# Cross-attention, attention across the batch, and top-two routed experts, with residuals

A Trainium2 kernel in Tile, and a series of changes to it. Each change is traced through the code, then its result is given.

The kernel runs masked cross-attention of `x` over `ctxT`, then an attention along the batch axis, then routes each token to two of eight experts. The first part is a Python-unrolled loop over steps `T`, into which `Plan.spread` mixes smaller pieces of work, while `half` generators carry the batch attention and the routing forward. Routed rows are scattered by `nc.gpsimd.indirect_dma_start` into the DRAM tile `table`, loaded back in 39 tiles of 128 rows, and passed through `expert_x`, `expert_up`, `expert_h` and `expert_down` by the `PIECES` loop; `final` then adds both gated expert results to `xt` and stores them. Tile orders accesses to SBUF and PSUM tiles, and `after` adds explicit waits for the DRAM rows.

## The inputs

The reference program's inputs, by name, type and shape:

~~~text
x: float32 [4, 512, 256]
ctx_1024: float32 [4, 1024, 256]
mask_BxS2_ik0: int32 [4, 1024]
L0_xattn_w_q: float32 [256, 256]
L0_xattn_w_k: float32 [256, 256]
L0_xattn_w_v: float32 [256, 256]
L0_xattn_w_o: float32 [256, 256]
L0_ffn_ln1_weight: float32 [256]
L0_ffn_ln1_bias: float32 [256]
L0_ffn_ln2_weight: float32 [256]
L0_ffn_ln2_bias: float32 [256]
L0_ffn_qkv_weight: float32 [384, 256]
L0_ffn_proj_weight: float32 [256, 256]
L0_ffn_router_weight: float32 [8, 256]
L0_ffn_moe_w1: float32 [8, 256, 512]
L0_ffn_moe_w2: float32 [8, 512, 256]
~~~

## The kernel

This version passes the check below. Parts that the changes do not touch are left out, as marked.

~~~python
from contextlib import ExitStack
import concourse.bass as bass
import concourse.tile as tile
from concourse import mybir
from concourse._compat import with_exitstack
F32 = mybir.dt.float32
I32 = mybir.dt.int32
AF = mybir.ActivationFunctionType
ALU = mybir.AluOpType
AX = mybir.AxisListType
PSUM = bass.MemoryType.PSUM
ENGINE = mybir.EngineType
P = 128
B, S, SK, D = 4, 512, 1024, 256
H, DK, KVH, REP = 16, 16, 4, 4
E, F = 8, 512
NQT = S // P
NKC = SK // P
NC = H // 4
KC = D // P
M = B * NC
EPS = 1e-5
SCALE = 0.25
MASKED = -40000.0
AHEAD = 10
PAIRED = 8 * M - AHEAD
VRING = 12
KRING = 3
ROW = D + E + 1
TOKENS = B * S
FAR = 1.0e6
FIRST, SECOND, TILES, EARLY_ALL = 9, 17, 39, 14
SHARED = 2 * E * KC * F + FIRST * ROW + 2 * D + 2 * S + 3 * D
LISTS = (FIRST, SECOND - FIRST, TILES - SECOND)
ORDERED = {ENGINE.PE, ENGINE.Activation, ENGINE.DVE, ENGINE.Pool, ENGINE.SP}
C_ROPE = 0
C_FOLD = C_ROPE + SK
C_ID = C_FOLD + P
C_DEN = C_ID + P
C_SPREAD = C_DEN + NC * H
C_KROWS = C_SPREAD + NC * P
C_QROW = C_KROWS + P
C_MAXROW = C_QROW + P
C_RANK = C_MAXROW + P
C_END = C_RANK + E
class Plan:
    VECTOR = 2.0
    def __init__(self):
        self.pieces = []
    def add(
        self, cost, first, last, f, *args, behind=None, lag=1, also=None, vector=0, slack=0
    ):
        waits = [(n, l) for n, l in ((behind, lag), (also, 1)) if n is not None]
        self.pieces.append([cost, first, last, f, args, waits, None, vector, slack])
        return len(self.pieces) - 1
    def chain(self, first, last, pieces, behind=None, other=()):
        slack = last - first - sum(p[1] for p in pieces)
        at = first
        chain = []
        for n, (cost, lag, vector, f, args) in enumerate(pieces):
            at += lag
            behind = self.add(
                cost,
                at,
                at + max(slack * (n + 1) // len(pieces), 0),
                f,
                *args,
                behind=behind,
                lag=lag,
                also=other[min(n + 3, len(other) - 1)] if other else None,
                vector=vector,
            )
            chain.append(behind)
        return chain
    def spread(self, start, end):
        steps = {T: [] for T in range(start, end)}
        left = sorted(range(len(self.pieces)), key=lambda n: (self.pieces[n][2], n))
        for T in range(start, end):
            rate, total = 0.0, 0.0
            for n in left:
# ... lines 81 to 83 left out
            for n in list(left):
                cost, first, last, f, args, waits, _, vector, _ = self.pieces[n]
                done = [(self.pieces[k][6], lag) for k, lag in waits]
                if first > T or not all(d is not None and d + lag <= T for d, lag in done):
                    continue
                if last > T and cost and taken and taken + cost / 2 > rate:
                    continue
                if last > T and vector and taken_vector + vector > self.VECTOR:
                    continue
                self.pieces[n][6] = T
                left.remove(n)
                taken += cost
                taken_vector += vector
        assert not left, [self.pieces[n] for n in left]
        self.level(start, end)
        for n in sorted(range(len(self.pieces)), key=lambda n: (self.pieces[n][2], n)):
            steps[self.pieces[n][6]].append(tuple(self.pieces[n][3:5]))
        return steps
    @staticmethod
    def length(T, cost, vector):
        if T < 0:
            return 0.1 * (cost + vector)
        own, vectors = (3.3, 2.5) if T < PAIRED else (2.2, 0.0)
        tensor = max(own + cost, 4.0 + 0.2 * cost if T < PAIRED else 0.0)
        late = max(vectors + vector - tensor, 0.0)
        return tensor + 0.7 * late + 0.1 * cost**2 + 0.05 * vector**2
    def level(self, start, end):
        cost, vector = dict.fromkeys(range(start, end), 0.0), dict.fromkeys(range(start, end), 0.0)
        follow = {n: [] for n in range(len(self.pieces))}
        for n, piece in enumerate(self.pieces):
            cost[piece[6]] += piece[0]
            vector[piece[6]] += piece[7]
            for k, lag in piece[5]:
                follow[k].append((n, lag))
        def change(T, sign, piece):
            c, v = sign * piece[0], sign * piece[7]
            return self.length(T, cost[T] + c, vector[T] + v) - self.length(T, cost[T], vector[T])
        moved = True
        while moved:
            moved = False
            for n, piece in enumerate(self.pieces):
                at = piece[6]
                low = max([piece[1], start] + [self.pieces[k][6] + lag for k, lag in piece[5]])
                high = min([piece[2] + piece[8], end - 1] + [self.pieces[k][6] - lag for k, lag in follow[n]])
                gain = -change(at, -1, piece)
                for T in range(low, high + 1):
                    if T != at and change(T, 1, piece) < gain - 0.01:
                        gain, piece[6] = change(T, 1, piece), T
                if piece[6] != at:
                    moved = True
                    for T, sign in ((at, -1), (piece[6], 1)):
                        cost[T] += sign * piece[0]
                        vector[T] += sign * piece[7]
@with_exitstack
def kernel_body(
    ctx: ExitStack,
    tc: tile.TileContext,
    x: bass.AP,
    ctxT: bass.AP,
    mask: bass.AP,
    wq: bass.AP,
    wk: bass.AP,
    wv: bass.AP,
# ... lines 147 to 158 left out
):
    nc = tc.nc
    keep = ctx.enter_context(tc.tile_pool(name="keep", bufs=1))
    k2 = ctx.enter_context(tc.tile_pool(name="k2", bufs=2))
    k3 = ctx.enter_context(tc.tile_pool(name="k3", bufs=3))
    psw = ctx.enter_context(tc.tile_pool(name="psw", bufs=4, space=PSUM))
    pss = ctx.enter_context(tc.tile_pool(name="pss", bufs=3, space=PSUM))
    pso = ctx.enter_context(tc.tile_pool(name="pso", bufs=1, space=PSUM))
    ahead = [False]
    def bank(name, maxima=False):
        if ahead[0] and not maxima:
            return pss.tile([P, 512], F32, tag="s", name=name)
        return psw.tile([P, 512], F32, tag="w", name=name)
    ident = keep.tile([P, P], F32, name="ident")
    rank = keep.tile([P, E], F32, name="rank")
    xt = keep.tile([P, B, NQT, D], F32, name="xt")
    wo_sb = keep.tile([P, KC, D], F32, name="wo_sb")
    qkv_sb = keep.tile([P, KC, 384], F32, name="qkv_sb")
    proj_sb = keep.tile([P, KC, D], F32, name="proj_sb")
    router_sb = keep.tile([P, KC, E], F32, name="router_sb")
    ln_sb = keep.tile([P, 4, KC], F32, name="ln_sb")
    power = keep.tile([P, 1], F32, name="power")
    shared = keep.tile([P, SHARED], F32, name="shared")
    given = [0]
    def part(n, size):
        at = [given[0] + size * i for i in range(n)]
        given[0] += n * size
        return [shared[:, a : a + size] for a in at]
    WEIGHTS = E * KC * F
    SLOT = H * 2 * DK
# ... lines 189 to 206 left out
    def turn(ring):
        n = turns[id(ring)] = turns.get(id(ring), -1) + 1
        return ring[n % len(ring)]
    nc.gpsimd.memset(power, -0.5)
    def power_of(v, n, tag, name):
        r = k2.tile([P, n], F32, tag=f"r{tag}", name=f"r{name}")
        nc.gpsimd.tensor_tensor(r, v, power.to_broadcast([P, n]), ALU.pow)
        return r
    def newton(v, r, n, tag, name):
        s = k2.tile([P, n], F32, tag=f"s{tag}", name=f"s{name}")
        nc.vector.scalar_tensor_tensor(s, v, -0.5, r, ALU.mult, ALU.mult)
        nc.vector.tensor_tensor(s, s, r, ALU.mult)
        nc.vector.scalar_tensor_tensor(r, s, 1.5, r, ALU.add, ALU.mult)
    def statistics(src, n, tag, name):
        st = k2.tile([P, n, 6], F32, tag=f"st{tag}", name=f"st{name}")
        mv = k2.tile([P, n, 2], F32, tag=f"mv{tag}", name=f"mv{name}")
        for i in range(n):
            nc.vector.bn_stats(st[:, i, :], src(i))
            nc.vector.bn_aggr(mv[:, i, :], st[:, i, :])
        return mv
    def transposed(dst, src, name, weight=None):
        ps = bank(name)
        for c in range(KC):
            for i in range(2):
# ... lines 231 to 233 left out
                )
        if weight is None:
            nc.scalar.copy(dst.rearrange("p c m -> p (c m)"), ps)
        else:
            for c in range(KC):
                nc.scalar.activation(
                    dst[:, c, :],
                    ps[:, 2 * c * P : 2 * (c + 1) * P],
                    AF.Identity,
                    bias=ln_sb[:, weight + 1, c : c + 1],
                    scale=ln_sb[:, weight, c : c + 1],
                )
    def wide(name, tag="wide", bufs=2):
        return k2.tile([P, KC, 2 * P], F32, tag=tag, name=name, bufs=bufs)
    def numbers(name, pattern, base, per_partition=0):
        n = 1
        for _, count in pattern:
            n *= count
        i = k2.tile([P, 64], I32, tag="numbers", name=f"{name}_i", bufs=1)
        nc.gpsimd.iota(i[:, 0:n], pattern=pattern, base=base, channel_multiplier=per_partition)
        f = keep.tile([P, n], F32, name=name)
        nc.gpsimd.tensor_copy(f, i[:, 0:n])
        return f
    table = tc.dram_tile([E * TOKENS, ROW], F32, name="table")
    given_rows = tc.dram_tile([2 * TOKENS, D], F32, name="given_rows")
    filled, scattered, returned = [], [], []
    gate = keep.tile([P, B, NQT, 2], F32, name="gate")
    named = {}
    def prepare():
        named["token"] = numbers("token", [[P, B * NQT]], TOKENS, 1)
        zeros = named["zeros"] = keep.tile([P, ROW], F32, name="zeros")
        nc.gpsimd.memset(zeros, 0.0)
        nc.gpsimd.memset(zeros[:, ROW - 1 : ROW], FAR)
        ones = named["ones"] = keep.tile([P, P], F32, name="ones")
        nc.gpsimd.memset(ones, 1.0)
        before = named["before"] = keep.tile([P, P], F32, name="before")
# ... lines 270 to 275 left out
        base = named["base"] = keep.tile([P, E], F32, name="base")
        nc.gpsimd.tensor_copy(base, base0)
        earlier = named["earlier"] = keep.tile([P, E, E], F32, name="earlier")
# ... lines 279 to 284 left out
    def fill(e):
        filled.append(
            nc.sync.dma_start(
                out=table[e * TOKENS : (e + 1) * TOKENS, :].rearrange("(k p) w -> p k w", p=P),
                in_=named["zeros"].unsqueeze(1).to_broadcast([P, TOKENS // P, ROW]),
            )
        )
    def after(inst, others):
        for o in others:
            tc.add_manual_dep(
                inst.ins,
                o.ins.name,
                mybir.DependencyInfo(mybir.DependencyClass.Sync, mybir.DependencyReason.DATA),
                reason="rows of a table",
            )
    keys, values = {}, {}
    HALF = 2 * H
    def norms_of(b, h):
        n = f"n{b}_{h}"
        mv = statistics(lambda i: xt[:, b, 2 * h + i, :], 2, "n", n)
        v = k2.tile([P, 2, 2], F32, tag="vn", name=f"v{n}")
        nc.vector.tensor_scalar(v[:, 0, :], mv[:, :, 1], EPS, None, ALU.add)
        nc.vector.reciprocal(v[:, 1, :], v[:, 0, :])
        nc.vector.tensor_tensor(v[:, 1, :], v[:, 1, :], mv[:, :, 1], ALU.mult)
        nc.vector.tensor_scalar(v[:, 1, :], v[:, 1, :], EPS, None, ALU.add)
        flat = v.rearrange("p a t -> p (a t)")
        return mv, flat, power_of(flat, 4, "n", n)
    def norms_end(b, h, mv, flat, r):
        n = f"{b}_{h}"
        newton(flat, r, 4, "n", f"n{n}")
        both = k2.tile([P, 2], F32, tag="both", name=f"both{n}")
        back = k2.tile([P, 2], F32, tag="back", name=f"back{n}")
        minus = k2.tile([P, 2], F32, tag="minus2", name=f"minus2{n}")
        nc.vector.tensor_tensor(both, r[:, 0:2], r[:, 2:4], ALU.mult)
        nc.vector.tensor_tensor(back, flat[:, 2:4], r[:, 2:4], ALU.mult)
        nc.vector.scalar_tensor_tensor(minus, mv[:, :, 0], -1.0, both, ALU.mult, ALU.mult)
        return both, back, minus
    late = {}
    def products_of(name, b):
        if b < B - 1:
            return k2.tile([P, B - 1, HALF, DK], F32, tag="pr", name=name, bufs=1)
        return late["pool"].tile([P, B, HALF, DK], F32, tag="prlast", name=name, bufs=2)
    def half(b, h):
        n = f"{b}_{h}"
        last = b == B - 1
        mv, *rest = norms_of(b, h)
        yield "D1.7 G1.1"
        both, back, minus = norms_end(b, h, mv, *rest)
        t0 = 2 * h
        if last:
            yield "D1.1!"
        hn = k2.tile([P, 2, D], F32, tag="hn", name=f"hn{n}")
        for i in range(2):
            src = xt[:, b, t0 + i, :]
            of = slice(i, i + 1)
            if last:
                nc.scalar.activation(
                    hn[:, i, :], src, AF.Identity, bias=minus[:, of], scale=both[:, of]
                )
            else:
                nc.vector.tensor_scalar(
                    hn[:, i, :], src, mv[:, i, 0:1], both[:, of], ALU.subtract, ALU.mult
                )
        yield "A1.2!"
        hT = wide(f"hT{n}")
        transposed(hT, lambda i: hn[:, i, :], f"psh{n}", 0)
        yield "P0.5 A1.1!"
        if h == 0:
            keys[b] = keep.tile([P, NQT, KVH * DK], F32, tag=f"keys{b}", name=f"keys{b}")
            values[b] = keep.tile([P, NQT, KVH * DK], F32, tag=f"values{b}", name=f"values{b}")
        q = k2.tile([P, 2, D], F32, tag="q", name=f"q{n}", bufs=1)
        for i in range(2):
# ... lines 357 to 368 left out
            copy(values[b][:, t0 + i, :], ps[:, D + KVH * DK : 384])
            yield "P1.3 A0.9!"
        def of_batch(kv, j):
            return (
                kv[j][:, t0 : t0 + 2, :]
                .rearrange("p t (k d) -> p (t k) d", d=DK)
                .unsqueeze(2)
                .to_broadcast([P, 2 * KVH, REP, DK])
            )
        def grouped(x):
            return x.rearrange("p (k r) d -> p k r d", r=REP)
        if b == 0:
# ... lines 381 to 383 left out
            at = k2.tile([P, HALF, DK], F32, tag="at", name=f"at{n}", bufs=1)
            nc.gpsimd.tensor_copy(grouped(at), of_batch(values, 0))
            yield
        else:
            def engine(j):
                return nc.vector if b >= 2 and j % 2 else nc.gpsimd
            pr = products_of(f"pr{n}", b)
            for j in range(b + 1):
# ... lines 392 to 398 left out
            sc = k2.tile([P, B, HALF], F32, tag="sc", name=f"sc{n}")[:, 0 : b + 1, :]
            top = k2.tile([P, HALF], F32, tag="top", name=f"top{n}")
# ... lines 401 to 405 left out
            if last:
                yield "D3!"
            nc.scalar.activation(sc, sc, AF.Exp, scale=SCALE)
            yield "A2.9"
            nc.vector.tensor_reduce(top, by_head, AX.X, ALU.add)
# ... lines 411 to 413 left out
            at = k2.tile([P, HALF, DK], F32, tag="at", name=f"at{n}", bufs=1)
            pr = products_of(f"pv{n}", b)
            for j in range(b + 1):
                engine(j).tensor_tensor(
                    grouped(pr[:, j] if j or last else at),
                    of_batch(values, j),
                    sc[:, j, :]
# ... lines 421 to 438 left out
        transposed(aT, lambda i: rows_of[:, i, :], f"psa{n}")
        yield "P0.5 A0.6!"
        h2 = k2.tile([P, 2, D], F32, tag="h2", name=f"h2{n}", bufs=1)
        for i in range(2):
# ... lines 443 to 453 left out
            )
            yield "P0.9 D0.5"
        mv2 = statistics(lambda i: h2[:, i, :], 2, "m", f"m{n}")
        v = k2.tile([P, 2], F32, tag="vm", name=f"vm{n}")
        nc.vector.tensor_scalar(v, mv2[:, :, 1], EPS, None, ALU.add)
        r = power_of(v, 2, "m", f"m{n}")
        nc.gpsimd.tensor_tensor(xt[:, b, t0 : t0 + 2, :], xt[:, b, t0 : t0 + 2, :], h2, ALU.add)
        yield "D1.4 G0.7"
        newton(v, r, 2, "m", f"m{n}")
        rows = k2.tile([P, 2, ROW], F32, tag="rows", name=f"rows{n}")
# ... lines 464 to 469 left out
        transposed(xT, lambda i: rows[:, i, :], f"psx{n}", 2)
        yield "P0.5 A1.1!"
        ps = bank(f"psl{n}")
        for i in range(2):
# ... lines 474 to 482 left out
        lg = k2.tile(small, F32, tag="lg", name=f"lg{n}")
        m = k2.tile([P, 2, 1], F32, tag="m", name=f"m{n}")
# ... lines 485 to 494 left out
        cand = k2.tile(small, F32, tag="cand", name=f"cand{n}")
        left = k2.tile(small, F32, tag="left", name=f"left{n}")
        ranks = rank.unsqueeze(1).to_broadcast(small)
        picks = k2.tile([P, 2, 2, E], F32, tag="picks", name=f"picks{n}")
        def largest(dst, src, k):
            g = gate[:, b, t0 : t0 + 2, k : k + 1]
            nc.vector.tensor_reduce(gate[:, b, t0 : t0 + 2, k], src, AX.X, ALU.max)
            nc.vector.tensor_tensor(cand, src, g.to_broadcast(small), ALU.is_equal)
            nc.vector.tensor_tensor(cand, cand, ranks, ALU.mult)
            nc.vector.tensor_reduce(m, cand, AX.X, ALU.max)
            nc.vector.tensor_tensor(dst, cand, m.to_broadcast(small), ALU.is_equal)
        largest(picks[:, 0], lg, 0)
        yield "D1.7"
        nc.vector.scalar_tensor_tensor(left, picks[:, 0], -2.0, lg, ALU.mult, ALU.add)
        largest(picks[:, 1], left, 1)
        chosen = k2.tile(small, F32, tag="chosen", name=f"chosen{n}")
# ... lines 511 to 524 left out
        place = k2.tile(small, F32, tag="place", name=f"place{n}")
# ... lines 526 to 535 left out
        pos = k2.tile([P, 2, 2], F32, tag="pos", name=f"pos{n}")
        nc.vector.tensor_reduce(pos, picks, AX.X, ALU.add)
        index = k2.tile([P, 2, 2], I32, tag="index", name=f"index{n}")
        nc.vector.tensor_copy(index, pos)
        yield "P1.1 D1"
        for i in range(2):
            for k in range(2):
                scatter(index[:, k, i : i + 1], rows[:, i, :], scattered, "rows")
                if len(scattered) == 1:
                    after(scattered[0], filled)
            yield "G2.6"
    def scatter(index, rows, group, name):
        inst = nc.gpsimd.indirect_dma_start(
            out=table,
            out_offset=bass.IndirectOffsetOnAxis(ap=index, axis=0),
            in_=rows,
            in_offset=None,
            bounds_check=E * TOKENS - 1,
            oob_is_err=False,
        )
        tc.declare_no_dep(inst.ins, group=name, reason="each writes rows of its own")
        tc.add_to_no_dep_group(name, inst.ins)
        group.append(inst)
    PARTS = [
# ... lines 560 to 564 left out
    done = keep.tile([P, E], F32, name="done")
    nc.vector.memset(done, 0.0)
    planned = {}
    def in_tiles(dst, n, name):
        ge = k2.tile([P, E, TOKENS // P], F32, tag="sc", name=f"ge{name}")
        over = [P, E, TOKENS // P]
        nc.vector.tensor_tensor(
            ge,
            n.unsqueeze(2).to_broadcast(over),
            named["full"].unsqueeze(1).to_broadcast(over),
            ALU.is_ge,
        )
        nc.vector.tensor_reduce(dst, ge, AX.X, ALU.add)
    def rows_so_far(pool, more, name):
        n = pool.tile([P, E], F32, tag=f"ln{name}", name=f"ln{name}")
        nc.vector.scalar_tensor_tensor(
            n, named["base"], more, named["base0"], ALU.add, ALU.subtract
        )
        return n
    def plan_list(pool, T, name, last):
        base0, count, G = named["base0"], named["count"], 2 * E if last else E
        n = pool.tile([P, G], F32, tag=f"lh{name}", name=f"lh{name}")
# ... lines 587 to 596 left out
        pairs = pool.tile([P, G, G], F32, tag=f"pairs{G}", name=f"pairs{name}")
        nc.vector.tensor_tensor(pairs, earlier, n.unsqueeze(1).to_broadcast([P, G, G]), ALU.mult)
        excl = pool.tile([P, G], F32, tag=f"excl{G}", name=f"excl{name}")
        incl = pool.tile([P, G], F32, tag=f"incl{G}", name=f"incl{name}")
# ... lines 601 to 603 left out
        end = pool.tile([P, 1], F32, tag=f"lend{name}", name=f"lend{name}")
        nc.vector.tensor_scalar(end, incl[:, G - 1 : G], -1.0, None, ALU.add)
        which = pool.tile([P, T], F32, tag=f"which{T}", name=f"which{name}")
        nc.vector.tensor_scalar(which, count[:, 0:T], end, None, ALU.min)
        past = pool.tile([P, T, G + 1], F32, tag=f"past{T}", name=f"past{name}")
        over = [P, T, G]
# ... lines 610 to 616 left out
        hot = pool.tile([P, T, G], F32, tag=f"hot{T}", name=f"hot{name}")
        nc.vector.tensor_tensor(hot, past[:, :, 0:G], past[:, :, 1:], ALU.subtract)
        v = pool.tile([P, G // E, E], F32, tag=f"lv{name}", name=f"lv{name}")
# ... lines 620 to 629 left out
        if not last:
            step = pool.tile([P, E], F32, tag=f"lstep{name}", name=f"lstep{name}")
# ... lines 632 to 636 left out
        sums = pool.tile([P, 2, T], F32, tag=f"sums{T}", name=f"sums{name}")
        temp = pool.tile([P, T, G], F32, tag=f"temp{T}", name=f"temp{name}")
# ... lines 639 to 649 left out
        at = pool.tile([P, 2, T], I32, tag=f"list{T}", name=f"list{name}")
        nc.vector.tensor_copy(at, sums)
        beyond = None
        if last:
            beyond = pool.tile([P, T], F32, tag="beyond", name=f"beyond{name}")
# ... lines 655 to 661 left out
    def memory_of(name, what, shape, kind):
        return (keep if name == "a" else late["pool"]).tile(
            shape, kind, tag=f"{what}{name}", name=f"{what}{name}"
        )
    def load_list(name, T, memory):
        hot, at, beyond = planned["c" if name == "d" else name]
        at0 = FIRST if name == "d" else 0
        of = slice(at0, at0 + T)
        rows = memory.rearrange("p (t w) -> p t w", w=ROW)
        first, end = {"a": (0, 16), "b": (16, 24), "c": (24, 32), "d": (0, 0)}[name]
        for i in range(T):
            n = at0 + i
            row = nc.sync.value_load(at[0:1, 0, n : n + 1], min_val=0, max_val=E * TOKENS - P)
            inst = nc.sync.dma_start(out=rows[:, i, :], in_=table[bass.ds(row, P), :])
            if i == 0:
                after(inst, scattered[first:end])
            tiles.append((name, i, rows[:, i, :], at[0:1, 1, n : n + 1]))
        number[name] = memory_of(name, "number", [P, T, 1], I32)
        lists[name] = rows, hot[:, of, :], None if beyond is None else beyond[:, of]
    def gates(name, i0, i1):
        rows, hot, beyond = lists[name]
        of = slice(i0, i1)
        T = i1 - i0
        g8 = k2.tile([P, LISTS[2] - FIRST, E], F32, tag="g8", name=f"g8{name}{i0}", bufs=1)[:, 0:T, :]
        to = k2.tile([P, LISTS[2] - FIRST], F32, tag="to", name=f"to{name}{i0}", bufs=1)[:, 0:T]
        nc.vector.tensor_tensor(g8, rows[:, of, D : D + E], hot[:, of, :], ALU.mult)
        nc.vector.tensor_reduce(to, g8, AX.X, ALU.add)
        nc.vector.scalar_tensor_tensor(
            to, to, -float(TOKENS), rows[:, of, D + E], ALU.mult, ALU.add
        )
        if beyond is not None:
            nc.vector.tensor_tensor(to, to, beyond[:, of], ALU.add)
        nc.vector.tensor_copy(number[name][:, of, 0], to)
    def load_weights(e):
        n = KC * F
        for w_sb, source, width in ((w1_sb, moe_w1, F), (w2_sb, moe_w2, D)):
            nc.sync.dma_start(
                out=w_sb[:, e * n : (e + 1) * n].rearrange("p (c f) -> p c f", f=width),
                in_=source[e].rearrange("(c p) f -> p c f", p=P),
            )
# ... lines 702 to 704 left out
    def divide(m):
        b, g = divmod(m, NC)
        if g == 0:
            on[b] = keep.tile([P, NQT, D], F32, tag="on", name=f"on{b}")
# ... lines 709 to 714 left out
        rec = k2.tile([P, NQT, 4], F32, tag="rec", name=f"rec{m}")
# ... lines 716 to 722 left out
    def transpose_o(b, h):
        onT[b, h] = wide(f"onT{b}_{h}", "onT", 1)
        transposed(onT[b, h], lambda i: on[b][:, 2 * h + i, :], f"pso{b}_{h}")
    def project_o(b, t):
        h, i = divmod(t, 2)
        ps = bank(f"psp{b}_{t}")
        for c in range(KC):
            nc.tensor.matmul(
                ps[:, 0:D],
                onT[b, h][:, c, i * P : (i + 1) * P],
                wo_sb[:, c, :],
                start=(c == 0),
                stop=(c == KC - 1),
            )
        nc.vector.tensor_tensor(xt[:, b, t, :], ps[:, 0:D], xt[:, b, t, :], ALU.add)
    halves = {(b, h): half(b, h) for b in range(B) for h in range(2)}
    with ExitStack() as actx:
        a1 = actx.enter_context(tc.tile_pool(name="a1", bufs=1))
        a2 = actx.enter_context(tc.tile_pool(name="a2", bufs=2))
        wk_sb, wq_sb, wv_sb = (w.rearrange("p (c m) -> p c m", c=KC) for w in w_ring)
        mask_sb = xn_all[0 : B * NKC, 0:P].bitcast(I32)
        kT = [
            kT_even.rearrange("p (g m) -> p g m", g=NC),
            a1.tile([P, NC, SK], F32, name="kT_odd"),
# ... lines 747 to 751 left out
        def load_ctx(b, h):
            ctx_sb[b, h] = turn(ctx_ring).rearrange("p (c s) -> p c s", c=KC)
            nc.sync.dma_start(
                out=ctx_sb[b, h],
                in_=ctxT[b].rearrange("(c p) s -> p c s", p=P)[:, :, h * 512 : (h + 1) * 512],
            )
# ... lines 758 to 761 left out
        load_ctx(0, 0)
        nc.sync.dma_start(out=xt[:, 0], in_=x[0].rearrange("(t p) d -> p t d", p=P))
        nc.sync.dma_start(out=wqp, in_=wq.rearrange("(c p) g m -> p c g m", p=P))
        load_ctx(0, 1)
        nc.scalar.dma_start(out=wv_sb, in_=wv.rearrange("(c p) m -> p c m", p=P))
        nc.scalar.dma_start(out=rank, in_=consts[:, C_RANK : C_RANK + E])
        for b in range(1, B):
            nc.sync.dma_start(out=xt[:, b], in_=x[b].rearrange("(t p) d -> p t d", p=P))
        for h in range(H):
            c, r = divmod(DK * h, P)
# ... lines 772 to 778 left out
        def heads(x):
            return x.rearrange("p (h d) -> p h d", d=2 * DK)
        vaug_first = a1.tile([P, NKC, SLOT], F32, name="vaug")
# ... lines 782 to 794 left out
        kept = a1.tile([P, B * NKC], F32, name="kept")
        nc.vector.tensor_copy(kept, ps[:, 0 : B * NKC])
        lost = a1.tile([P, B * NKC], F32, name="lost")
# ... lines 798 to 806 left out
        nc.vector.tensor_copy(fac_all, ps[:, 0 : NKC * 2 * DK])
        def rotate(engine, dst, src, f):
            a = turn(ra_ring).rearrange("p (h d) -> p h d", d=DK)
            r = turn(rb_ring).rearrange("p (h d) -> p h d", d=DK)
            def over(x):
                return x.unsqueeze(1).to_broadcast([P, H, x.shape[-1]])
            engine.tensor_tensor(a, src, over(f[:, 0:DK]), ALU.mult)
            for i in range(2):
# ... lines 815 to 819 left out
                )
            engine.tensor_tensor(dst, a, r, ALU.add)
        kfac, xn, xnT, xstat = {}, {}, {}, {}
        def mask_batch(b):
            kfac[b] = turn(kfac_ring).rearrange("p (k d) -> p k d", d=2 * DK)
            nc.gpsimd.tensor_tensor(
                kfac[b],
                fac,
                kept[:, b * NKC : (b + 1) * NKC].unsqueeze(2).to_broadcast([P, NKC, 2 * DK]),
                ALU.mult,
            )
        def context(b, kc, c):
            h, i = divmod(kc, 4)
            return ctx_sb[b, h][:, c, i * P : (i + 1) * P]
        def unpaired(w, c):
            return w[:, c].rearrange("p g (j s d) -> p (g j) s d", s=2, d=DK)[:, :, 0, :]
        def project_k(b, kc):
# ... lines 837 to 850 left out
            spot = spots[kc] if b == 0 else kaug[n % KRING]
            engine = nc.vector if b == 0 and kc in (1, 3) else nc.gpsimd
            rotate(engine, spot[:, :, 0:DK], ks, kfac[b][:, kc, :])
            engine.tensor_copy(
                spot[:, :, DK + 1], lost[:, n : n + 1].to_broadcast([P, H])
            )
        def transpose_k(b, kc):
            ps = bank(f"pskt{b}_{kc}")
            spot = spots[kc] if b == 0 else kaug[(b * NKC + kc) % KRING]
            for g in range(NC):
                nc.tensor.transpose(
                    ps[:, g * P : (g + 1) * P],
                    spot[:, 4 * g : 4 * g + 4, :].rearrange("p j d -> p (j d)"),
                    ident,
                )
            nc.scalar.copy(
                kT[b % 2][:, :, kc * P : (kc + 1) * P], ps.rearrange("p (g m) -> p g m", m=P)
            )
# ... lines 869 to 882 left out
        def statistics_x(b, h):
            n = f"x{b}_{h}"
            mv = statistics(lambda i: xt[:, b, 2 * h + i, :], 2, "x", n)
            v = k2.tile([P, 2], F32, tag="vx", name=f"v{n}")
            minus = k2.tile([P, 2], F32, tag="minus", name=f"minus{n}")
            nc.vector.tensor_scalar(v, mv[:, :, 1], EPS, None, ALU.add)
            nc.vector.tensor_scalar(minus, mv[:, :, 0], -1.0, None, ALU.mult)
            xstat[b, h] = minus, v, power_of(v, 2, "x", n)
        def normalize_x(b, h):
# ... lines 892 to 894 left out
            for i in range(2):
                engine = nc.vector if b == 0 else nc.gpsimd
                engine.tensor_scalar(
                    xn[b, h][:, i, :],
                    xt[:, b, 2 * h + i, :],
                    minus[:, i : i + 1],
                    r[:, i : i + 1],
# ... lines 902 to 904 left out
        def transpose_x(b, h):
            xnT[b, h] = xnT_all.rearrange("p (c m) -> p c m", c=KC)
            transposed(xnT[b, h], lambda i: xn[b, h][:, i, :], f"psx{b}_{h}")
        def project_q(b, t):
# ... lines 909 to 921 left out
            nc.scalar.copy(qs, ps[:, 0:D].rearrange("p (h d) -> p h d", d=DK))
            engine = nc.vector if b == 0 and t in (1, 2) else nc.gpsimd
            rotate(engine, qaug[b % 2][:, t, :, 0:DK], qs, fac[:, t, :])
        q1, q2, mx, av, ex = {}, {}, {}, {}, {}
        def transpose_q(m, with_maximum):
            b, g = divmod(m, NC)
            name = f"qt{1 + with_maximum}_{m}"
            q = a2.tile([P, S], F32, tag="q2", name=name) if with_maximum else turn(q1_ring)
# ... lines 930 to 941 left out
        def maximum(m, c, j):
            b, g = divmod(m, NC)
            t, h = divmod(c, 2) if m else (c % NQT, c // NQT)
            if m not in mx:
                mx[m] = a2.tile([P, NQT, 4, 2], F32, tag="mx", name=f"mx{m}")
# ... lines 947 to 956 left out
        def maxima_done(m):
            b, g = divmod(m, NC)
            nc.vector.tensor_reduce(
                qaug[b % 2][:, :, 4 * g : 4 * g + 4, DK], mx[m], AX.X, ALU.max, negate=True
            )
        def numerators(m, kc, j, own=True):
# ... lines 963 to 965 left out
            ps = pss.tile([P, 512], F32, tag="s", name=name) if own else bank(name)
# ... lines 967 to 973 left out
            ex[m, kc, j] = a2.tile([P, S], F32, tag="ex", name=f"ex{m}_{kc}_{j}", bufs=8)
            nc.scalar.activation(ex[m, kc, j], ps, AF.Exp, scale=SCALE)
        def products(m, kc):
            b, g = divmod(m, NC)
            if kc == 0:
                av[m] = pso.tile([P, S], F32, tag="av", name=f"av{m}")
# ... lines 980 to 987 left out
            if kc == NKC - 1:
                oraw[m] = k2.tile([P, S], F32, tag="oraw", name=f"oraw{m}", bufs=1)
                nc.scalar.copy(oraw[m], av[m])
        def compact(dst, src):
            for c in range(KC):
                nc.gpsimd.tensor_copy(
                    dst[:, c].rearrange("p (h d) -> p h d", d=DK), unpaired(src, c)
                )
        plan = Plan()
        START, END = -AHEAD, 8 * M + 1
# ... lines 998 to 1004 left out
        for b in range(B):
# ... lines 1006 to 1057 left out
            for kc in range(NKC):
# ... lines 1059 to 1062 left out
                k = projected[kc] if b else None
                if kc == 3 and b + 1 < B:
                    plan.add(0, start, 32 * b + 2, load_ctx, b + 1, 1, behind=p, lag=0, also=k)
                if kc == 7 and b + 2 < B:
                    plan.add(0, start, 32 * b + 6, load_ctx, b + 2, 0, behind=p, lag=0, also=k)
            if b == B - 1:
# ... lines 1069 to 1076 left out
            for h in range(2):
                start = 32 * b + (40 if b < 2 else 38) + 4 * h
                parts = PARTS
                if b == 2:
                    parts = parts[: -1 - 5 * h]
                parts = [(cost, lag, vector, next, (halves[b, h], None)) for cost, lag, vector in parts]
                last = start + (28, 34, 0)[b] if b < 2 else END - 2 + h
                chain = plan.chain(start, last, parts, behind=p, other=chain)
# ... lines 1085 to 1137 left out
        def others_memory():
            compact(wk_sb, wkp)
            compact(wq_sb, wqp)
            for v in vaug[NKC:]:
                nc.gpsimd.memset(v[:, :, DK:], 1.0)
            nc.gpsimd.memset(qaug[1][:, :, :, DK:], 0.0)
            nc.gpsimd.memset(qaug[1][:, :, :, DK + 1 : DK + 2], 1.0)
# ... lines 1145 to 1152 left out
        ):
            steps[T][0:0] = [(f, args) for f, *args in work]
        for T in range(START, END):
            ahead[0] = T < 0
# ... lines 1157 to 1164 left out
            for half_ in range(2 if m < M else 0):
                for i in range(2):
                    if T >= 0:
                        maximum(m, c, 2 * i + half_)
                    if T < 0 and half_ == 0:
                        maximum(m, c, 2 * i)
                        maximum(m, c, 2 * i + 1)
                    if n >= 0:
                        numerators(n, kc, 2 * i + 1 - half_)
                if half_ == 0 and T >= 1:
                    products(*divmod(T - 1, 8))
            if m < M and c == 7:
                maxima_done(m)
            for f, args in steps.get(T, ()):
                f(*args)
    epool = ctx.enter_context(tc.tile_pool(name="experts", bufs=1))
    late["pool"] = epool
    earlier = late["earlier"] = epool.tile([P, 2 * E, 2 * E], F32, name="earlier2")
# ... lines 1183 to 1192 left out
    start = late["start"] = epool.tile([P, 2 * E], F32, name="start")
    xT_of, weights_of, h_of, ps_of = {}, {}, {}, {}
    def expert_x(k):
        x = tiles[k][2]
        ps = bank(f"psxe{k}")
        for c in range(KC):
            nc.tensor.transpose(ps[:, c * P : (c + 1) * P], x[:, c * P : (c + 1) * P], ident)
        xT_of[k] = turn(xTe_ring).rearrange("p (c m) -> p c m", c=KC)
        for c in range(KC):
            nc.scalar.activation(
# ... lines 1203 to 1205 left out
                bias=ln_sb[:, 3, c : c + 1],
                scale=ln_sb[:, 2, c : c + 1],
            )
    def expert_up(k, c):
        if c == 0:
            weights_of[k] = nc.tensor.value_load(tiles[k][3], min_val=0, max_val=(E - 1) * KC * F)
            ps_of[k] = pss.tile([P, F], F32, tag="s", name=f"psu{k}")
        nc.tensor.matmul(
# ... lines 1214 to 1222 left out
    def expert_h(k):
        ps = pss.tile([P, F], F32, tag="s", name=f"psg{k}")
        for f in range(F // P):
            nc.tensor.transpose(ps[:, f * P : (f + 1) * P], h_of[k][:, f * P : (f + 1) * P], ident)
        nc.scalar.copy(h_of[k], ps)
    def expert_down(k, c):
        if c == 0:
            ps_of[k] = pso.tile([P, 512], F32, tag="av", name=f"psy{k}")[:, 0:D]
# ... lines 1231 to 1238 left out
        if c == 0:
            return
        name, i, _, _ = tiles[k]
        y = turn(y_ring)
        nc.scalar.copy(y, ps_of[k])
# ... lines 1244 to 1252 left out
        tc.add_to_no_dep_group("results", inst.ins)
        returned.append(inst)
    def final(b):
        y = epool.tile([P, 2, NQT, D], F32, tag="prlast", name=f"y{b}", bufs=2)
        for h in range(2):
            of = slice(2 * h, 2 * h + 2)
            for k in range(2):
                row = k * TOKENS + b * S + 2 * h * P
                inst = nc.sync.dma_start(
                    out=y[:, k, of, :],
                    in_=given_rows[row : row + 2 * P, :].rearrange("(t p) d -> p t d", p=P),
                )
                if h + k == 0:
                    after(inst, {0: returned[0:early], B - 1: returned[early:]}.get(b, ()))
        yield "G4"
        for h in range(2):
            of = slice(2 * h, 2 * h + 2)
            for t in (2 * h, 2 * h + 1):
                y0, y1, x_ = y[:, 0, t, :], y[:, 1, t, :], xt[:, b, t, :]
                g0, g1 = (gate[:, b, t, k : k + 1] for k in range(2))
                if b == B - 1 and h == 1:
                    nc.scalar.activation(y0, y0, AF.Copy, scale=g0)
                    nc.gpsimd.tensor_tensor(y0, y0, x_, ALU.add)
                else:
                    nc.vector.scalar_tensor_tensor(y0, y0, g0, x_, ALU.mult, ALU.add)
                nc.vector.scalar_tensor_tensor(y1, y1, g1, y0, ALU.mult, ALU.add)
            nc.sync.dma_start(
                out=out[b].rearrange("(t p) d -> p t d", p=P)[:, of, :], in_=y[:, 1, of, :]
            )
            yield "D1.9"
    early = SECOND + EARLY_ALL
    ENDS = {"a": (FIRST,), "b": (LISTS[1],), "c": (2, FIRST), "d": (LISTS[2] - FIRST,)}
    def second():
        yield from halves[2, 0]
        yield from halves[2, 1]
        yield from plan_list(epool, LISTS[1], "b", False)
        load_list("b", LISTS[1], epool.tile([P, LISTS[1] * ROW], F32, name="rows_b"))
        in_tiles(start[:, E:], rows_so_far(epool, P - 1.0, "till"), "till")
        nc.vector.tensor_copy(start[:, 0:E], done)
    def third():
        divide(M - 1)
        yield "A0.7 P0.5 D0.8!"
        for h in range(2):
            transpose_o(B - 1, h)
            yield "P0.5 A0.6!"
            for t in (2 * h, 2 * h + 1):
                project_o(B - 1, t)
            yield "P1.7 D0.5!"
            begin(halves[B - 1, h], "c")
    def last_list():
        yield from plan_list(epool, LISTS[2], "c", True)
        load_list("c", FIRST, rows_a)
        rest = LISTS[2] - FIRST
        load_list("d", rest, epool.tile([P, rest * ROW], F32, name="rows_d"))
    def finals():
        for b in range(B - 1):
            yield from final(b)
    clock = dict.fromkeys("PADG", 0.0)
    HOP, EARLY = 0.15, 2.5
    going = {}
    def passed(work):
        at = clock["P"]
        for together in work.rstrip("!").split():
            ends = []
            for item in together.split("|"):
                clock[item[0]] = max(clock[item[0]], at) + float(item[1:])
                ends.append(clock[item[0]])
            at = max(ends) + HOP
        return at if work.endswith("!") else at - EARLY
    def begin(work, name=None):
        going[work] = clock["P"], name
    def others():
        for work in list(going):
            while work in going and going[work][0] <= clock["P"]:
                name = going[work][1]
                done = next(work, None)
                if done is None:
                    del going[work]
                    if name == "c" and not any(n == "c" for _, n in going.values()):
                        begin(last_list())
                else:
                    going[work] = passed(done), name
    PIECES = (
        (3, expert_down, (0,), "P0.9"),
        (3, expert_down, (1,), "P0.9 A0.5 G1.2"),
        (2, expert_h, (), "P0.5 A0.6"),
        (1, expert_up, (0,), "P0.9"),
        (1, expert_up, (1,), "P0.9 A0.65"),
        (0, expert_x, (), "P0.3 A1"),
    )
    begin(third())
    begin(second())
    others()
    n = 0
    while going or n < len(tiles) + 3:
        if n < len(tiles) or not going:
            for behind, piece, args, work in PIECES:
                k = n - behind
                if not 0 <= k < len(tiles):
                    continue
                piece(k, *args)
                passed(work)
                name, i = tiles[k][0:2]
                starts = (0,) + ENDS[name]
                if piece is expert_x and i in starts:
                    gates(name, i, starts[starts.index(i) + 1])
                if piece is expert_down and args == (1,) and len(returned) == early:
                    begin(finals())
                others()
            n += 1
        else:
            clock["P"] = min(at for at, _ in going.values())
            others()
    for _ in final(B - 1):
        pass
def _constants():
    import numpy as np
# ... lines 1370 to 1390 left out
def _paired(w):
    import numpy as np
    v = w.reshape(NC, 4, DK // 2, 2, D)
    return np.ascontiguousarray(
        np.stack([v, v[:, :, :, ::-1]], 2).reshape(NC, P, D).transpose(2, 0, 1)
    )
# ... lines 1397 to 1420 left out
def kernel(**inputs):
    import concourse.bacc as bacc
    import numpy as np
    from concourse.bass_utils import run_bass_kernel_spmd
    nc = bacc.Bacc("TRN2", target_bir_lowering=False, num_devices=1)
    arrays, args = {}, []
    for name, a in _laid_out(inputs).items():
        a = np.ascontiguousarray(a)
        arrays[f"in_{name}_dram"] = a
        args.append(
            nc.dram_tensor(
# ... lines 1432 to 1434 left out
    args.append(nc.dram_tensor("out_0_dram", (B, S, D), F32, kind="ExternalOutput").ap())
    with tile.TileContext(nc) as tc:
        kernel_body(tc, *args)
    r = run_bass_kernel_spmd(nc, [arrays], core_ids=[0])
    return r.results[0]["out_0_dram"]
~~~

## The check

Each version is built for the chip and then run in the instruction-level simulator with its race detector on. The run must end, and the outputs must be finite and agree with the reference within bounds. A version can fail by a data race (a PSUM bank conflict among them), a semaphore race, a deadlock, NaN or inf, wrong values, a read of memory that it has not written, or a refusal by the build. The simulator fills memory that was never written with NaN and refuses most reads of bytes that still belong to an earlier tile. Tile gives a tile its slot at its first write; tiles of one tag take their slots in the order in which the code first writes them, while other ready work may be reordered; a deadlock over slots is found when the kernel is built.

## Change 1, to the kernel above

~~~diff
--- before.py
+++ after.py
@@ -1268,14 +1268,10 @@
         for h in range(2):
             of = slice(2 * h, 2 * h + 2)
             for t in (2 * h, 2 * h + 1):
-                y0, y1, x_ = y[:, 0, t, :], y[:, 1, t, :], xt[:, b, t, :]
-                g0, g1 = (gate[:, b, t, k : k + 1] for k in range(2))
-                if b == B - 1 and h == 1:
-                    nc.scalar.activation(y0, y0, AF.Copy, scale=g0)
-                    nc.gpsimd.tensor_tensor(y0, y0, x_, ALU.add)
-                else:
-                    nc.vector.scalar_tensor_tensor(y0, y0, g0, x_, ALU.mult, ALU.add)
-                nc.vector.scalar_tensor_tensor(y1, y1, g1, y0, ALU.mult, ALU.add)
+                for k, dst, add in ((0, y[:, 0, t, :], xt[:, b, t, :]), (1, y[:, 1, t, :], y[:, 0, t, :])):
+                    nc.vector.scalar_tensor_tensor(
+                        dst, y[:, k, t, :], gate[:, b, t, k : k + 1], add, ALU.mult, ALU.add
+                    )
             nc.sync.dma_start(
                 out=out[b].rearrange("(t p) d -> p t d", p=P)[:, of, :], in_=y[:, 1, of, :]
             )
~~~

The change folds the gated sum in final into one loop over k of nc.vector.scalar_tensor_tensor calls, and drops the Activation and Pool path for the last half of the last batch. Two things are to be checked: whether the k = 1 instruction reads y[:, 0, t, :] only after the k = 0 instruction has written it, and whether each in-place call pairs its own gate column with the right addend.

For each `t` the tuple yields k = 0 first, with `dst` equal to `y[:, 0, t, :]`, then k = 1, whose `add` is that same slice. Both calls run on `nc.vector` and touch one tile, so Tile records the read after the write and places a wait. The Trainium skill's VectorE page says that the pipeline drain alone does not make such a read safe and a semaphore does. The k = 1 call therefore reads the finished sum, and the store of `y[:, 1, of, :]` is held behind it in the same way.

With k = 0 the call forms `y[:, 0, t, :]` times gate column 0 plus `xt[:, b, t, :]`. With k = 1 it forms `y[:, 1, t, :]` times column 1 plus that sum. The loads put `row = k * TOKENS + b * S + 2 * h * P` into `y[:, k, of, :]`, so rows and gates share k. Each `dst` is exactly its own first input, element for element, with no shifted overlap. The dropped branch formed the same product and the same addition for `b == B - 1 and h == 1`, so that half keeps its value.

Verdict: it passes the check.

Result: the version passed the check.

## Change 2, on top of change 1

~~~diff
--- before.py
+++ after.py
@@ -1353,7 +1353,8 @@
                 if piece is expert_x and i in starts:
                     gates(name, i, starts[starts.index(i) + 1])
                 if piece is expert_down and args == (1,) and len(returned) == early:
-                    begin(finals())
+                    for b in range(B - 1):
+                        begin(final(b))
                 others()
             n += 1
         else:
~~~

The change starts final(b) for each of the first three batches as its own entry in going, where finals() ran them one after another. Two things are to be checked: whether the third y tile can obtain one of the two prlast slots before its first load, and whether the given_rows loads of batches 1 and 2 stay behind the wait on returned[0:early].

`final` takes `y` from tag `prlast` with `bufs=2`. The three `begin` calls enter `going` at `clock["P"]`, and `others()` steps them in that order. A first `next` writes four `nc.sync` loads and yields "G4"; `passed` returns at least `clock["P"]` + 4 + 0.15 - 2.5, so the `while` leaves that generator for the next one. All twelve loads thus stand in the code before any sum or store.

Batches 0 and 1 take both slots, leaving none. Batch 2's first load needs one back. Batch 0 gives its slot up only after its last reader, the h = 1 store of `y[:, 1, of, :]`, which the code writes behind that load on `nc.sync`, whose engine `ENGINE.SP` is in `ORDERED`; batch 1's stores stand there too. The load waits for a slot, the slot for a store, and the store for the load.

Only batch 0's `h + k == 0` load carries `returned[0:early]`. Batch 1's first write follows it on `nc.sync`, whose sequencer waits before dispatch, and batch 2's comes later still. That order holds, but the slots never free.

Verdict: it deadlocks.

Result: the version deadlocked.

~~~text
DeadlockException: Deadlock detected!
Tile y2_8730 (needed by I-8731, InstDMACopy from kernel.py::1261) is waiting for a slot of tag 'prlast' of pool 'experts' (bufs=2); all of that tag's slots are held by y0_8720, y1_8725.
If the tiles on a line above must be live at the same time, raise bufs= for their tag or give some of them another tag.
  line 1433, in kernel: with tile.TileContext(nc) as tc:
~~~

## Change 3, to the kernel above

~~~diff
--- before.py
+++ after.py
@@ -1333,18 +1333,17 @@
                 else:
                     going[work] = passed(done), name
     PIECES = (
-        (3, expert_down, (0,), "P0.9"),
-        (3, expert_down, (1,), "P0.9 A0.5 G1.2"),
-        (2, expert_h, (), "P0.5 A0.6"),
         (1, expert_up, (0,), "P0.9"),
         (1, expert_up, (1,), "P0.9 A0.65"),
-        (0, expert_x, (), "P0.3 A1"),
+        (0, expert_x, (), "P0.25 A0.8"),
+        (2, expert_down, (0,), "P0.9"),
+        (2, expert_down, (1,), "P0.9 A0.5 G1.3"),
     )
     begin(third())
     begin(second())
     others()
     n = 0
-    while going or n < len(tiles) + 3:
+    while going or n < len(tiles) + 2:
         if n < len(tiles) or not going:
             for behind, piece, args, work in PIECES:
                 k = n - behind
@@ -1356,7 +1355,7 @@
                 starts = (0,) + ENDS[name]
                 if piece is expert_x and i in starts:
                     gates(name, i, starts[starts.index(i) + 1])
-                if piece is expert_down and args == (1,) and len(returned) == early:
+                if piece is expert_down and args == (1,) and k == early - 1:
                     begin(finals())
                 others()
             n += 1
~~~

The change removes expert_h from PIECES, reorders the remaining pieces, moves expert_down to two tiles behind, shortens the loop bound to match, and starts finals() by testing k against early - 1. Two things are to be checked: whether returned holds all early scatters when finals() begins, and whether h_of[k] has the hidden dimension on partitions when expert_down reads it.

`early` is SECOND + EARLY_ALL = 17 + 14 = 31. `expert_down` returns early for c = 0 and reaches `returned.append(inst)` for c = 1, once per tile and in order of k. After the call with k = 30, `returned` holds the 31 scatters of tiles 0 to 30, so `k == early - 1` picks the same moment as the length test. With 39 tiles the bound 39 + 2 lets n reach 40, and k = 38 is still served.

`expert_up` accumulates into `ps_of[k]`, a `[P, F]` tile: 128 tokens on partitions, 512 hidden values along the free dimension. `expert_h` transposed the four 128-column blocks of `h_of[k]` and copied them back, giving hidden on partitions. No other printed line calls it. `w2_sb` is loaded with `"(c p) f -> p c f"`, so its partitions are hidden rows, and the skill's TensorE page gives a matmul as `lhsT.T @ rhs`, a sum over partitions.

`expert_down` is unchanged and now gets tokens on those partitions. Every block is still 128 by 128, so nothing refuses it, and each product pairs a token index with a hidden row. The expert outputs are wrong.

Verdict: it gives wrong values.

Result: the version gave wrong values.

~~~text
output 0 (4, 512, 256): relative error 1.061e+00 (under 2e-2 is asked for); farthest at (0, 239, 141): -12.584942817687988 for 19.541065216064453
~~~

## Change 4, on top of change 1

~~~diff
--- before.py
+++ after.py
@@ -1300,9 +1300,6 @@
         load_list("c", FIRST, rows_a)
         rest = LISTS[2] - FIRST
         load_list("d", rest, epool.tile([P, rest * ROW], F32, name="rows_d"))
-    def finals():
-        for b in range(B - 1):
-            yield from final(b)
     clock = dict.fromkeys("PADG", 0.0)
     HOP, EARLY = 0.15, 2.5
     going = {}
@@ -1353,7 +1350,8 @@
                 if piece is expert_x and i in starts:
                     gates(name, i, starts[starts.index(i) + 1])
                 if piece is expert_down and args == (1,) and len(returned) == early:
-                    begin(finals())
+                    for b in range(B - 1):
+                        begin(final(b))
                 others()
             n += 1
         else:
~~~

The change deletes the finals generator and begins final(b) separately for each of the first three batches once returned reaches early entries. Two things are to be checked: whether every given_rows load of batches 1 and 2 is issued after the scatters in returned[0:early] complete, and whether three y tiles begun together can share the two prlast slots without a cycle of waits.

In `final`, the `after` call sits under `h + k == 0`, and its table names only batch 0, with `returned[0:early]`, and batch B - 1; batches 1 and 2 get `()`. All these loads go through `nc.sync`, and tiles of tag `prlast` are first written in code order, so batch 1's first load follows batch 0's waiting one. The Trainium skill's DMA page places a semaphore wait on the issuing sequencer, before dispatch. The loads of batches 1 and 2 therefore go out after the 31 scatters.

The tag has `bufs=2`. Inside one `others()` pass, each new generator writes its four loads and yields "G4". Its next turn is at least 4 + 0.15 - 2.5 = 1.65 beyond `clock["P"]`, so the pass moves on, and three tiles are opened before any is summed.

Batch 0 holds slot one and batch 1 slot two. Batch 2's first load waits for a release. A release needs the h = 1 store of `y[:, 1, of, :]` from batch 0 or 1, and the code writes both stores after that load on `nc.sync`, whose engine `ENGINE.SP` is in `ORDERED`. Load, slot and store wait on one another in a ring.

Verdict: it deadlocks.

Result: the version deadlocked.

~~~text
DeadlockException: Deadlock detected!
Tile y2_8730 (needed by I-8731, InstDMACopy from kernel.py::1261) is waiting for a slot of tag 'prlast' of pool 'experts' (bufs=2); all of that tag's slots are held by y0_8720, y1_8725.
If the tiles on a line above must be live at the same time, raise bufs= for their tag or give some of them another tag.
  line 1430, in kernel: with tile.TileContext(nc) as tc:
~~~
